# A change to a kernel

A Trainium2 kernel in raw Bass. Each change is traced through the code before it is run; then its result is given, and at the end why.

## The kernel

This version passes the check below. Parts that the changes do not touch are left out, as marked.

~~~python
from contextlib import ExitStack
import concourse.bass as bass
from concourse import mybir
ALU = mybir.AluOpType
ACT = mybir.ActivationFunctionType
F32 = mybir.dt.float32
AX_X = mybir.AxisListType.X
P = 128
CH = 512
N_STATE = 16
DPT = P // N_STATE
QUAD = 32
NQ = P // QUAD
KPQ = QUAD // DPT
TPB = NQ * KPQ
EPS = 1e-5
class Norm:
    FREE = 2
    def __init__(self, nc, sb, sem, k, xT):
        self.nc, self.avg, self.eps, self.xT = nc, k["avg"], k["eps"], xT
        self.z, self.zc, self.rstd = sb("norm_z", [P, 2, CH]), sb("norm_zc", [P, 2, CH]), sb("norm_rstd", [P, CH])
# ... lines 22 to 24 left out
        self.zc_ready = sem("norm_zc_ready")
# ... lines 26 to 28 left out
        self.rstd_ready = sem("norm_rstd_ready")
        self.x_ready = sem("norm_x_ready")
    def add_residual(self, dve, c, half, out_ps, bias=0.0):
# ... lines 32 to 46 left out
    def centre(self, dve, c, bank):
# ... lines 48 to 51 left out
        for half in range(2):
            self.nc.vector.tensor_tensor(self.zc[:, half], src[:, half], bank,
                                         ALU.subtract).then_inc(self.zc_ready, 1)
    def square(self, act, c):
        act.wait_ge(self.zc_ready, c * 2 + 4)
        self.nc.scalar.activation(self.sq[:], self.zc[:], ACT.Square).then_inc(self.sq_ready, 1)
# ... lines 58 to 62 left out
    def deviation(self, act, c, bank):
# ... lines 64 to 67 left out
        self.nc.scalar.activation(self.rstd[:], self.rstd[:], ACT.Exp, scale=-0.5).then_inc(self.rstd_ready, 1)
    def scale(self, dve, c):
        dve.wait_ge(self.rstd_ready, c + 2)
        at = c % (self.xT.shape[2] // CH)
        for half in range(2):
            self.nc.vector.tensor_tensor(self.xT[:, half, bass.ts(at, CH)], self.zc[:, half], self.rstd[:], ALU.mult
                                         ).then_inc(self.x_ready, 1)
# ... lines 75 to 77 left out
def layer0(nc, xT, k, wa, wb, next_weights):
    T = xT.shape[2]
    NCH = T // CH
    NT = 2 * TPB
# ... lines 82 to 85 left out
    REP, AB, HR, HC, RING = 2, 4, 4, 8, 3
# ... lines 87 to 96 left out
    ORDER = ("mean_a", "var_a", "logits", "turn", "proj0", "back", "proj1", "proj2", "mean_b", "var_b")
    with ExitStack() as ctx:
        def sb(name, shape, dt=F32):
            return ctx.enter_context(nc.sbuf_tensor("ab_" + name, shape, dt))
        def sem(name):
            return ctx.enter_context(nc.semaphore("ab_" + name))
# ... lines 103 to 117 left out
        b_rep = sb("b_rep", [P, 2, CH])
        c_rep = sb("c_rep", [P, 2, CH])
# ... lines 120 to 123 left out
        carry = sb("carry", [P, NT])
        hc = sb("hc", [P, HC, CH])
        za, zb, zc = sb("za", [P, 2, CH]), sb("zb", [P, 2, CH]), sb("zc", [P, 2, CH])
# ... lines 127 to 156 left out
        v_ready = sem("v_ready")
        drive_ready = sem("drive_ready")
        h_ready = sem("h_ready")
# ... lines 160 to 197 left out
        def is_int(c, *values):
            return isinstance(c, int) and c in values
# ... lines 200 to 207 left out
        def item(i, name):
            if not isinstance(i, int):
                return i * len(ORDER) - 6 + ORDER.index(name)
            before = 3 + sum(has(j, m) for j in range(i) for m in ORDER)
# ... lines 212 to 286 left out
        def _(pe):
# ... lines 288 to 296 left out
            def replicate(c, n):
# ... lines 298 to 300 left out
                pe.wait_ge(h_ready, c * NT + n + 1 + AB - REP)
                nc.tensor.matmul(rep_ps[n % REP][:], sel_rep[:, j % 2 * KPQ + kk, :], xa[:, 2 * m + j // 2, :],
                                 start=True, stop=True).then_inc(rep_ready, 1)
            def add_states(c, n):
# ... lines 305 to 307 left out
                pe.wait_ge(hc_ready, c * NT + n + 1 + HR)
# ... lines 309 to 436 left out
        def _(act):
# ... lines 438 to 448 left out
            def high_a(c, m):
                act.wait_ge(x_loaded, (c * 2 + m + 1) * 32)
                if positive(c):
                    act.wait_ge(rep_ready, (c - 1) * NT + TPB * (m + 1))
                nc.scalar.copy(xa[:, 2 * m:2 * m + 2, :], raw_x[:]).then_inc(xa_high, 1)
            def decay_of(c, s, n):
                if n == 0:
                    act.wait_ge(step_ready, c + 1)
                act.wait_ge(h_ready, c * NT + n + 1)
                nc.scalar.activation(decay[:, n % AB, :], step[:, s, :], ACT.Exp,
                                     scale=a_cols[:, n:n + 1]).then_inc(decay_ready, 1)
# ... lines 460 to 471 left out
            def activate(i, n, g):
# ... lines 473 to 480 left out
                nc.scalar.activation(tanh[:], gate_ps[:], ACT.Tanh, scale=0.5).then_inc(tanh_ready, 1)
# ... lines 482 to 489 left out
            def deviation_exp(done, c):
                act.wait_ge(done, c * 2 + 1)
                nc.scalar.activation(work_ps[:], work_ps[:], ACT.Exp, scale=-0.5).then_inc(done, 1)
            def iteration(i, s):
                for n in range(STEPS):
# ... lines 495 to 507 left out
                    if n == Q_SQUARE_A and has(i, "var_a"):
                        act.wait_ge(zca_ready, i * 2)
                        nc.scalar.activation(za[:], zc[:], ACT.Square).then_inc(sqa_ready, 1)
# ... lines 511 to 513 left out
                    if n == Q_LOGITS and has(i, "logits"):
# ... lines 515 to 517 left out
                        nc.scalar.copy(xb[0][:, 1 - s], xT[:, :, cols(i - 1)]).then_inc(xb_high, 1)
# ... lines 519 to 537 left out
                    if has(i, "proj0"):
                        if n in Q_SPREAD:
                            j = Q_SPREAD.index(n)
                            if j == 0:
                                act.wait_ge(hc_ready, i * NT + HR)
# ... lines 543 to 545 left out
                    if n == Q_SQUARE_B and has(i, "var_b"):
                        act.wait_ge(zcb_ready, (i - 1) * 2)
                        nc.scalar.activation(zb[:], zc[:], ACT.Square).then_inc(sqb_ready, 1)
# ... lines 549 to 567 left out
        def _(pool):
# ... lines 569 to 574 left out
            def weigh_state(c, s, n):
                pool.wait_ge(h_ready, c * NT + n + 1 + AB)
                pool.wait_ge(y_ready, c * NT + n + 1)
# ... lines 578 to 594 left out
            def iteration(i, s):
                for n in range(STEPS):
# ... lines 597 to 599 left out
                    if n == 2 and below(i, NCH):
                        pool.wait_ge(hc_ready, i * NT + n + HR)
                        low_a(i, 1)
                    if n == Q_SPREAD[0] + 2 and has(i, "proj0"):
                        pool.wait_ge(hc_ready, i * NT + n + HR)
# ... lines 605 to 621 left out
        def _(dve):
            def scaled_input(c, s, n):
                if n == 0:
                    dve.wait_ge(work_left, 1 if is_int(c, 0) else item(c - 1, "proj0") + 1)
                dve.wait_ge(rep_ready, c * NT + n + 1)
                nc.vector.scalar_tensor_tensor(out=rep_ps[n % REP][:], in0=rep_ps[n % REP][:],
                                               scalar=inv_a[:, n:n + 1], in1=b_rep[:, s, :],
                                               op0=ALU.mult, op1=ALU.mult).then_inc(v_ready, 1)
            def driving(c, n):
                dve.wait_ge(v_ready, c * NT + n + 1)
                dve.wait_ge(decay_ready, c * NT + n + 1)
# ... lines 633 to 635 left out
            def scan(c, n):
                dve.wait_ge(drive_ready, c * NT + n + 1)
                dve.wait_ge(hc_ready, c * NT + n + 1)
                if n % NQ == 0:
                    dve.wait_ge(carry_ready, c * (NT // NQ) + n // NQ + 1)
                nc.vector.tensor_tensor_scan(out=h[:, n % HR, :], data0=decay[:, n % AB, :],
                                             data1=rep_ps[n % REP][:], initial=carry[:, n:n + 1],
                                             op0=ALU.mult, op1=ALU.add).then_inc(h_ready, 1)
            def keep_last_states(c, n):
                dve.wait_ge(h_ready, c * NT + n + NQ + AB)
                nc.vector.reduce_max(carry[:, n:n + NQ], h[:, n % HR:n % HR + NQ, CH - 1:CH], axis=AX_X
                                     ).then_inc(carry_ready, 1)
            def residual_a(c, m):
                dve.wait_ge(y_ready, c * NT + TPB * (m + 1) + HC)
                nc.vector.tensor_tensor(za[:, m], xT[:, m, cols(c)], y_ps[:], ALU.add).then_inc(za_ready, 1)
            def gated_input(g):
                dve.wait_ge(tanh_ready, g + 1)
                nc.vector.scalar_tensor_tensor(out=tanh[:], in0=tanh[:], scalar=1.0, in1=gate_ps[:],
                                               op0=ALU.add, op1=ALU.mult).then_inc(gated_ready, 1)
            def gate_times_up(i, n, g):
# ... lines 656 to 659 left out
                nc.vector.scalar_tensor_tensor(out=up_ps[:], in0=up_ps[:], scalar=raw_d[:, slot, D + 1:D + 2],
                                               in1=tanh[:], op0=ALU.add, op1=ALU.mult).then_inc(prod_ready, 1)
# ... lines 662 to 675 left out
            def scale(c, done):
                for half in range(2):
                    nc.vector.tensor_tensor(xT[:, half, cols(c)], zc[:, half], work_ps[:], ALU.mult
                                            ).then_inc(done, 1)
# ... lines 680 to 694 left out
            def share(i):
# ... lines 696 to 698 left out
                for b in range(BPC):
                    nc.vector.tensor_scalar(w_c[:, b, 0:NE], rest[:, b, :], total[:, b:b + 1], None, ALU.mult
                                            ).then_inc(route, 1)
            def iteration(i, s):
                for n in range(STEPS):
                    g = expert_at(i, n)
                    tile = n < NT and below(i, NCH)
# ... lines 706 to 719 left out
                    if n == Q_SCALE_A and has(i, "var_a"):
                        dve.wait_ge(deva_ready, i * 2)
                        scale(i - 1, xa_done)
# ... lines 723 to 728 left out
                    if n == Q_RES0 and below(i, NCH):
                        if not is_int(i, 0):
                            dve.wait_ge(work_ready, item(i, "var_a") + 1)
                        residual_a(i, 0)
                    if n == Q_RES_B and not is_int(i, 0, 1):
# ... lines 734 to 736 left out
                    if n == Q_SCALE_B and has(i, "var_b"):
                        dve.wait_ge(devb_ready, (i - 1) * 2)
                        scale(i - 2, xb_done)
                        dve.wait_ge(xb_done, (i - 1) * 2)
                        dve.sem_inc(work_left, 1)
            def centre_a(i):
                dve.wait_ge(work_ready, item(i, "mean_a") + 1)
                for half in range(2):
                    nc.vector.tensor_tensor(zc[:, half], za[:, half], work_ps[:], ALU.subtract
# ... lines 746 to 748 left out
            def centre_b(i):
# ... lines 750 to 752 left out
                for half in range(2):
                    nc.vector.tensor_tensor(zc[:, half], zb[:, half], work_ps[:], ALU.subtract
# ... lines 755 to 760 left out
            nc.vector.memset(carry[:], 0.0)
# ... lines 762 to 764 left out
            dve.sem_inc(h_ready, AB)
            dve.sem_inc(carry_ready, NT // NQ)
            over_chunks(dve, NCH, lambda c, s, first, last: iteration(c, s))
            iteration(NCH, 0)
            iteration(NCH + 1, 1)
class ScanWeights:
    LOADS = 7 * 16
    def __init__(self, nc, ctx, w):
        D, DI = 2 * P, w["out_w"].shape[0]
        NM, RANK = DI // P, w["dt_w"].shape[0]
        def sb(name, shape):
            return ctx.enter_context(nc.sbuf_tensor("c_" + name, shape, F32))
        in_w = sb("in_w", [P, 2, 2 * DI])
        x_w = sb("x_w", [P, NM, P])
        dt_w = sb("dt_w", [RANK, DI])
# ... lines 780 to 782 left out
        a_cols = sb("a_cols", [P, N_STATE * NM])
# ... lines 784 to 795 left out
def layer1_scan(nc, xT, k, w, weights):
    T = xT.shape[2]
    NCH = T // CH
    DI = w["out_w"].shape[0]
    NM = DI // P
    RANK = w["dt_w"].shape[0]
    TAPS = w["conv_w"].shape[2]
    HALO = TAPS - 1
    PAIR = 2
    PAIRS = NM // PAIR
    NU = N_STATE * PAIRS
# ... lines 807 to 812 stand in the diff
            return ctx.enter_context(nc.sbuf_tensor("c_" + name, shape, dt))
        def sem(name):
            return ctx.enter_context(nc.semaphore("c_" + name))
        y_ps = [ctx.enter_context(nc.psum_tensor(f"c_y_ps{i}", [P, CH], F32)) for i in range(PAIR)]
# ... lines 817 to 839 stand in the diff
        const_ready = sem("const_ready")
        x_ready = sem("x_ready")
        x_left = sem("x_left")
        halo_ready = sem("halo_ready")
# ... lines 844 to 848 left out
        b_low = sem("b_low")
        dtp_ready = sem("dtp_ready")
        dtp_left = sem("dtp_left")
        dt_ready = sem("dt_ready")
# ... lines 853 to 858 stand in the diff
        h_ready = sem("h_ready")
        carry_ready = sem("carry_ready")
        hc_ready = sem("hc_ready")
        y_ready = sem("y_ready")
# ... lines 863 to 870 left out
        zc_ready = sem("zc_ready")
        sq_ready = sem("sq_ready")
        var_ready = sem("var_ready")
        rstd_ready = sem("rstd_ready")
        scaled = sem("scaled")
        block = ctx.enter_context(nc.Block())
        LOADS = ScanWeights.LOADS
        CONSTS = 7
        def is_int(c, *values):
            return isinstance(c, int) and c in values
        @block.sync
# ... lines 882 to 901 stand in the diff
        def _(pe):
            def project_x(r, m):
                if m == 0:
                    if is_int(r, 1):
                        pe.wait_ge(dtp_left, NM)
                    elif not is_int(r, 0):
# ... lines 908 to 914 stand in the diff
                for half in range(2):
                    done = nc.tensor.matmul(out[:], in_w[:, half, m * P:(m + 1) * P], xT[:, half, bass.ts(r, CH)],
                                            start=(half == 0), stop=(half == 1))
                done.then_inc(x_ready, 1)
            def convolve(r, m, taps):
# ... lines 920 to 925 left out
                out = (bank_a, bank_b)[m % 2]
# ... lines 927 to 931 left out
            def project_u(r, s, ms):
                if ms[0] == 0:
                    pe.wait_ge(cv_left, (r + 1) * NM)
                    pe.wait_ge(u_ready, r + 1)
                for m in ms:
                    done = nc.tensor.matmul(bank_b[:], x_w[:, m, :], u[:, s, m, :],
                                            start=(m == 0), stop=(m == NM - 1))
                if ms[-1] == NM - 1:
                    done.then_inc(xd_ready, 1)
            def project_dt(r, m):
                if m == 0:
                    pe.wait_ge(xd_left, r * 2 + 2)
                elif m == 1:
                    if not is_int(r, 0, 1):
# ... lines 946 to 950 left out
                out = (bank_b, bank_a)[m % 2]
                nc.tensor.matmul(out[:], dt_w[:, m * P:(m + 1) * P], x_dbl[0:RANK, :],
                                 start=True, stop=True).then_inc(dtp_ready, 1)
            def project_gate(c, m, first, last):
# ... lines 955 to 957 left out
                elif m == 1:
                    pe.wait_ge(zc_ready, (c + 1) * 2)
                else:
                    pe.wait_ge(gp_left, c * NM + 1 if m == 2 else c * NM + 3)
                out = (bank_a, bank_b, bank_a, bank_a)[m]
                i = NM + m
                for half in range(2):
                    done = nc.tensor.matmul(out[:], in_w[:, half, i * P:(i + 1) * P], xT[:, half, bass.ts(c, CH)],
                                            start=(half == 0), stop=(half == 1))
                done.then_inc(gp_ready, 1)
            def project_out(c, half, ms, last):
                if half == 0 and ms[0] == 0:
# ... lines 970 to 973 left out
                if half == 1 and ms[0] == 0:
                    pe.wait_ge(z_ready, c * 2 + 1)
                for m in ms:
                    if half == 0 and m % PAIR == 0:
                        pe.wait_ge(gated, c * PAIRS + m // PAIR + 1)
                    done = nc.tensor.matmul(bank_a[:], out_w[:, m, half * P:(half + 1) * P], gate[:, m, :],
                                            start=(m == 0), stop=(m == NM - 1))
                if ms[-1] == NM - 1:
                    done.then_inc(out_ready, 1)
            def mean(c):
# ... lines 984 to 986 left out
                src = z[:] if c >= 0 else xT[:, :, bass.ts(NCH - 1, CH)]
                nc.tensor.matmul(bank_b[:], k["avg"], src[:, 0], start=True, stop=False)
                nc.tensor.matmul(bank_b[:], k["avg"], src[:, 1], start=False, stop=True).then_inc(mean_ready, 1)
            def variance(c):
                pe.wait_ge(sq_ready, c + 2)
                pe.wait_ge(gp_left, (c + 1) * NM + 2)
                nc.tensor.matmul(bank_b[:], k["avg"], z[:, 0], start=True, stop=False)
                nc.tensor.matmul(bank_b[:], k["avg"], z[:, 1], start=False, stop=True).then_inc(var_ready, 1)
# ... lines 995 to 1003 stand in the diff
                if n == 0 and not (is_int(c, 0) and pair == 0):
                    pe.wait_ge(skip_ready, c * NM + pair * PAIR)
                pe.wait_ge(hc_ready, c * NU + q + 1 + HR)
                for m in range(PAIR):
                    done = nc.tensor.matmul(y_ps[m][:], k["ident"], hc[:, q % HC, m, :],
                                            start=(n == 0), stop=(n == N_STATE - 1))
                done.then_inc(y_ready, 1)
            def chunk(c, s, first, last):
# ... lines 1012 to 1018 stand in the diff
                        add_states(c, q - 2)
                    elif q < 2 and not first:
                        add_states(c - 1, NU + q - 2)
                    if not last:
                        if q < 4:
                            project_x(r, q)
                        elif q < 12:
                            convolve(r, (q - 4) // 2, ((0, 1), (2, 3))[q % 2])
                        elif q in (14, 15):
                            project_u(r, t, ((0, 1), (2, 3))[q % 2])
                        elif 18 <= q < 22:
                            project_dt(r, q - 18)
                    if not first:
                        if q in (12, 13):
                            project_out(c - 1, 0, ((0, 1), (2, 3))[q % 2], last)
                        elif q in (16, 17):
# ... lines 1035 to 1041 stand in the diff
                    if q in (23, 24, 25, 27):
                        project_gate(c, (23, 24, 25, 27).index(q), first, last)
                    if q >= 2 and (q - 2) % N_STATE == 0:
                        add_states(c, q - 2)
            pe.wait_ge(loaded, LOADS)
# ... lines 1047 to 1055 left out
            spread_b(0, 0, 0)
# ... lines 1057 to 1062 left out
        def _(act):
            def leave_x(r, m):
                act.wait_ge(x_ready, r * NM + m + 1)
                act.wait_ge(halo_ready, r + 1)
                nc.scalar.copy(xin[:, m, HALO:], (bank_a, bank_b)[m % 2][:]).then_inc(x_left, 1)
            def leave_conv(r, s, m):
                act.wait_ge(cv_ready, r * NM + m + 1)
                if not is_int(r, 0, 1) and m % PAIR == 0:
                    act.wait_ge(gated, (r - 2) * PAIRS + m // PAIR + 1)
                nc.scalar.activation(u[:, s, m, :], (bank_a, bank_b)[m % 2][:], ACT.Identity,
# ... lines 1073 to 1079 left out
            def leave_x_dbl(r, s):
                act.wait_ge(xd_ready, r + 1)
                if not is_int(r, 0):
                    act.wait_ge(c_stored, r * 16)
                    act.wait_ge(b_low, r)
                nc.scalar.copy(b_parts[RANK:, s, :], bank_b[RANK:, :]).then_inc(xd_left, 1)
                nc.scalar.copy(x_dbl[:], bank_b[:]).then_inc(xd_left, 1)
            def leave_dt(r, s, m):
                act.wait_ge(dtp_ready, r * NM + m + 1)
                if m == 0 and not is_int(r, 0, 1):
                    act.wait_ge(dtu_ready, (r - 1) * PAIRS)
                nc.scalar.activation(dt[:, s, m, :], (bank_b, bank_a)[m % 2][:], ACT.Identity,
                                     bias=dt_b[:, m:m + 1]).then_inc(dtp_left, 1)
            def softplus(r, s, pair, pairs):
                ms = slice(pair * PAIR, (pair + pairs) * PAIR)
                act.wait_ge(dtp_left, r * NM + (pair + pairs) * PAIR)
                nc.scalar.activation(dt[:, s, ms], dt[:, s, ms], ACT.Softplus).then_inc(dt_ready, pairs)
            def leave_gate(c, m):
                act.wait_ge(gp_ready, c * NM + m + 1)
                if m == 0 and not is_int(c, 0):
                    act.wait_ge(out_ready, c * 2)
                nc.scalar.copy(gate[:, m, :], (bank_a, bank_b, bank_a, bank_a)[m][:]).then_inc(gp_left, 1)
            def activate_gate(c):
                act.wait_ge(gp_left, (c + 1) * NM)
                nc.scalar.activation(gate[:], gate[:], ACT.Silu).then_inc(gate_ready, 1)
            def square(c):
                act.wait_ge(zc_ready, c * 2 + 4)
                nc.scalar.activation(z[:], zc[:], ACT.Square).then_inc(sq_ready, 1)
            def deviation(c):
# ... lines 1109 to 1115 stand in the diff
            def chunk(c, s, first, last):
                r, t = c + 1, 1 - s
                for q in range(NU):
                    pair, n = q // N_STATE, q % N_STATE
                    if n == 0:
                        act.wait_ge(dt_ready, c * PAIRS + pair + 1)
                    for i in (q * PAIR, q * PAIR + 1):
                        m = pair * PAIR + i % PAIR
                        act.wait_ge(h_ready, c * NT + i + 1)
                        nc.scalar.activation(decay[:, i % DEC, :], dt[:, s, m, :], ACT.Exp,
                                             scale=a_cols[:, n * NM + m:n * NM + m + 1]).then_inc(decay_ready, 1)
                    if q >= HR:
                        keep_last_states(c, q - HR)
                    elif not first:
                        keep_last_states(c - 1, NU - HR + q)
                    if q == 0 and not first:
                        leave_gate(c - 1, 3)
                        activate_gate(c - 1)
                    if not last:
                        if 5 <= q < 9:
                            leave_x(r, q - 5)
                        elif q in (10, 12, 14, 16):
                            leave_conv(r, t, (q - 10) // 2)
                        elif q == 17:
                            keep_halo(r)
                            activate_u(r, t)
                        elif q == 20:
                            leave_x_dbl(r, t)
                        elif 23 <= q < 27:
                            leave_dt(r, t, q - 23)
                    if q == 26 and not last:
                        softplus(r, t, 0, PAIRS)
# ... lines 1148 to 1154 left out
            nc.scalar.activation(a_cols[:], a_cols[:], ACT.Exp).then_inc(a_exp, 1)
# ... lines 1156 to 1173 left out
        def _(pool):
            def pair_of(pair):
                return slice(pair * PAIR, (pair + 1) * PAIR)
            def low(r, s):
                pool.wait_ge(xd_left, r * 2 + 2)
                nc.gpsimd.tensor_tensor(b_parts[BLO:, s, :], x_dbl[BLO:, :], b_parts[BLO:, s, :].bitcast(F32),
                                        ALU.subtract).then_inc(b_low, 1)
                pool.wait_ge(b_low, r + 1)
            def weigh_input(r, s, pair):
# ... lines 1183 to 1194 stand in the diff
                    pool.wait_ge(c_loaded[q % BC], (c * (NU // BC) + q // BC + 1) * 16)
                    pool.wait_ge(h_ready, c * NT + (q + 1) * PAIR + DEC)
                    pool.wait_ge(y_ready, c * NU + q + 1)
# ... lines 1198 to 1206 stand in the diff
                            pool.wait_ge(hc_ready, c * NU + q + 1 + HR)
# ... lines 1208 to 1213 stand in the diff
            apply_gate(NCH - 1, 1, 0)
            apply_gate(NCH - 1, 1, 1)
        @block.vector
        def _(dve):
            def product(c, s, q):
# ... lines 1219 to 1244 stand in the diff
                    at = pair * PAIR + m
                    nc.vector.scalar_tensor_tensor(out=u[:, s, at, :], in0=u[:, s, at, :],
                                                   scalar=d_skip[:, at:at + 1], in1=y_ps[m][:],
                                                   op0=ALU.mult, op1=ALU.add).then_inc(skip_ready, 1)
            def residual(c, half):
                dve.wait_ge(out_ready, c * 2 + half + 1)
                if half == 0:
                    dve.wait_ge(var_ready, c + 1)
                x = xT[:, half, bass.ts(c, CH)]
                nc.vector.tensor_tensor(x if c == NCH - 1 else z[:, half], x, bank_a[:], ALU.add
                                        ).then_inc(z_ready, 1)
# ... lines 1256 to 1273 stand in the diff
                    if not first:
                        if q == 2:
                            skip(c - 1, 1 - s, 1)
                        if q == 15:
                            residual(c - 1, 0)
                        if q == 18:
# ... lines 1280 to 1287 stand in the diff
            nc.vector.memset(carry[:], 0.0).then_inc(const_ready, 1)
            for m in range(NM):
                for j in range(TAPS):
                    done = nc.vector.tensor_scalar(conv_diag[:, m, j, :], k["ident"], conv_w[:, m, j:j + 1], None,
                                                   ALU.mult)
            done.then_inc(const_ready, 1)
            nc.vector.memset(b_parts[0:RANK].bitcast(F32), 0.0).then_inc(const_ready, 1)
            nc.vector.memset(sel_b[0:RANK].bitcast(F32), 0.0).then_inc(const_ready, 1)
            for rows in (slice(RANK, BLO), slice(BLO, P)):
                one = k["ident"][rows, rows.start:rows.start + N_STATE]
                nc.vector.tensor_copy(sel_b[rows], one.unsqueeze(2).broadcast_to([BLO - RANK, N_STATE, P])
                                      ).then_inc(const_ready, 1)
            dve.wait_ge(a_exp, 1)
            nc.vector.tensor_scalar(a_cols[:], a_cols[:], -1.0, None, ALU.mult).then_inc(const_ready, 1)
            dve.wait_ge(const_ready, CONSTS)
            dve.sem_inc(h_ready, DEC)
# ... lines 1304 to 1309 left out
def layer1_experts(nc, xT, k, w):
    T = xT.shape[2]
    NCH = T // CH
# ... lines 1313 to 1318 left out
    NU = E * GROUPS
    NADD = NU - GROUPS
    HM, UP, EO, PR, WR = 8, 3, 2, 4, 8
    PAIRS = NU // 2
# ... lines 1323 to 1327 left out
    def small(c, u):
        if c + 1 < NCH:
# ... lines 1330 to 1332 left out
            for at, i in ((U_LOGITS, LOGITS), (U_TURN, TURN), (U_BACK, BACK)):
                if u == at:
# ... lines 1335 to 1346 left out
    for c in range(NCH):
        for u in range(PAIRS):
# ... lines 1349 to 1353 left out
    with ExitStack() as ctx:
        def is_int(c, *values):
            return isinstance(c, int) and c in values
        def sb(name, shape, dt=F32):
            return ctx.enter_context(nc.sbuf_tensor("d_" + name, shape, dt))
        def sem(name):
            return ctx.enter_context(nc.semaphore("d_" + name))
        up_ps = [ctx.enter_context(nc.psum_tensor(f"d_up{i}", [P, 2, CH], F32)) for i in range(UP)]
        ring = [ctx.enter_context(nc.psum_tensor(f"d_ring{i}", [P, CH], F32)) for i in range(2)]
        w_dram = nc.dram_tensor("d_w_scratch", (2, GROUPS, HPG, E, CH), F32, kind="Internal").ap()
# ... lines 1364 to 1411 left out
        norm = Norm(nc, sb, sem, k, xT)
        ROUTE, PICKS = 11, 7
        NSPLIT = 6
        def bank(kind, c, i=0):
# ... lines 1416 to 1419 left out
        def _(sp):
# ... lines 1421 to 1448 left out
            def store_out(c):
                sp.wait_ge(norm.x_ready, c * 2 + 4)
                sp.dma_start(k["out"][:, :, bass.ts(c, CH)], xT[:, :, bass.ts(c, CH)]).then_inc(k["stored"], 16)
# ... lines 1452 to 1457 left out
        def _(pe):
            def take(kind, c, i=0):
                at = number[kind, c, i]
                if at >= 2:
                    kind, c, i = ring_uses[at - 2]
# ... lines 1463 to 1466 left out
                    elif kind == "mean":
                        pe.wait_ge(norm.zc_ready, c * 2 + 4)
# ... lines 1469 to 1480 left out
            def product(c, s, i):
                take("item", c, i)
                work_ps = bank("item", c, i)
                if HEAD0 <= i < LOGITS:
                    pe.wait_ge(high_ready, c * GROUPS + (i - HEAD0) // HPG + 1)
                    pe.wait_ge(low_ready, c * GROUPS + (i - HEAD0) // HPG + 1)
                elif i == LOGITS:
                    pe.wait_ge(head_ready, (c + 1) * HEADS)
                if i < HEAD0:
                    for half in range(2):
                        last = nc.tensor.matmul(work_ps[:], heads_w[:, half, i * P:(i + 1) * P],
                                                xT[:, half, bass.ts(c, CH)],
                                                start=(half == 0), stop=(half == 1))
                elif i < LOGITS:
                    g, j = (i - HEAD0) // HPG, (i - HEAD0) % HPG
                    for part in range(2):
                        last = nc.tensor.matmul(work_ps[:], sel[:, j, part, :], parts[:, g, part, :],
                                                start=(part == 0), stop=(part == 1))
                elif i == LOGITS:
                    for g in range(HEADS):
                        last = nc.tensor.matmul(work_ps[:], emb[:, g, :], heads[:, s, g, :],
                                                start=(g == 0), stop=(g == HEADS - 1))
                elif i == TURN:
                    pe.wait_ge(logit_kept, c + 1)
                    for b in range(BPC):
                        last = nc.tensor.transpose(work_ps[:, b * P:(b + 1) * P], logit[:, b * P:(b + 1) * P],
                                                   k["ident"])
                else:
                    pe.wait_ge(route, (c + 1) * ROUTE)
                    for b in range(BPC):
                        last = nc.tensor.transpose(
                            work_ps[:, b * P:(b + 1) * P],
                            probs[:, b * HEADS:(b + 1) * HEADS, :].rearrange("p g e -> p (g e)"), k["ident"])
                last.then_inc(work_ready, 1)
# ... lines 1515 to 1590 left out
        def _(act):
# ... lines 1592 to 1598 left out
            def exp(c):
                act.wait_ge(route, c * ROUTE + 2)
                nc.scalar.activation(probs[:], probs[:], ACT.Exp).then_inc(exp_ready, 1)
# ... lines 1602 to 1780 left out
def build(nc, d, T):
    with ExitStack() as ctx:
        def sb(name, shape):
            return ctx.enter_context(nc.sbuf_tensor(name, shape, F32))
        xT = sb("xT", [P, 2, T])
# ... lines 1786 to 1793 left out
        with ExitStack() as scan_ctx:
            of_scan = {n[2:]: a for n, a in d.items() if n.startswith("c_")}
            weights = ScanWeights(nc, scan_ctx, of_scan)
            with ExitStack() as spread_ctx:
                sel_sum = spread_ctx.enter_context(nc.sbuf_tensor("sel_sum", [P, KPQ, QUAD], F32))
                k["sel_sum"] = sel_sum
                with nc.Block() as block:
# ... lines 1801 to 1804 left out
                    def _(sp):
                        x = d["xT"].rearrange("(h p) t -> p h t", p=P)
                        sp.dma_start(xT[:, :, 0:2 * CH], x[:, :, 0:2 * CH]).then_inc(loaded, 16)
# ... lines 1808 to 1810 left out
                        sp.dma_start(xT[:, :, 2 * CH:], x[:, :, 2 * CH:]).then_inc(rest_loaded, 16)
# ... lines 1812 to 1816 left out
def kernel(**inputs):
# ... lines 1818 to 1821 left out
    T = inputs["L0_attn_sequence"].shape[1]
# ... lines 1823 to 1883 left out
~~~

## The check

Each version is built for the chip and then run in the instruction-level simulator with its race detector on. The run must end, and the outputs must be finite and agree with the reference within bounds. A version can fail by a data race, a semaphore race, a deadlock, NaN or inf, wrong values, a read of memory that it has not written, or a refusal by the build. The simulator fills memory that was never written with NaN and refuses most reads of bytes that still belong to an earlier tile. The race detector takes semaphore waits and drains, with what follows from them, as order. Queue order serves between TensorE's matmuls and transposes, except in the row-tile case below; on another engine it does not order a compute instruction's write after an earlier compute instruction's read, whatever the distance. It also counts as data races, when nothing orders them, two engines on one PSUM bank and 32-partition quadrant, reads included; two matmuls from different row tiles of one tiling mode into one bank and quadrant; and two Pool instructions in which different Q7 cores both read or both write the same 16 partitions, the cores being counted from each operand's start partition. A wait on an engine's compute instruction covers its earlier compute instructions. Most reads of SBUF or PSUM bytes last written under another tensor's name are refused, padding included.

## Change 1, to the kernel above

~~~diff
--- before.py
+++ after.py
@@ -807,6 +807,11 @@
     NT = NU * PAIR
     DEC, HR, HC, BC, BR = 8, 4, 4, 4, 2
     BLO = P - 2 * N_STATE
+    OWN_N = (5, 10, 15)
+    OWN = [pair * N_STATE + n for pair in range(PAIRS) for n in OWN_N]
+    SPREAD = [q for q in range(NU) if q not in OWN]
+    NS = len(SPREAD)
+    LEAD = 4
     F32R = mybir.dt.float32r
     with ExitStack() as ctx:
         def sb(name, shape, dt=F32):
@@ -817,23 +822,26 @@
         b_ps = [ctx.enter_context(nc.psum_tensor(f"c_b_ps{i}", [P, CH], F32)) for i in range(BR)]
         v_ps = [ctx.enter_context(nc.psum_tensor(f"c_v_ps{i}", [P, CH], F32)) for i in range(PAIR)]
         bank_a, bank_b = [ctx.enter_context(nc.psum_tensor(f"c_work_{i}", [P, CH], F32)) for i in "ab"]
-        c_dram = nc.dram_tensor("c_c_scratch", (2, N_STATE, CH), F32, kind="Internal").ap()
+        c_dram = nc.dram_tensor("c_bc_scratch", (2, 2, N_STATE, CH), F32, kind="Internal").ap()
         in_w, x_w, dt_w, out_w, conv_w, vecs, a_cols, loaded = weights.all
         conv_b, dt_b, d_skip = vecs[:, 0], vecs[:, 1], vecs[:, 2]
         xin = sb("xin", [P, NM, HALO + CH])
         u = sb("u", [P, 2, NM, CH])
         gate = sb("gate", [P, NM, CH])
         dt = sb("dt", [P, 2, NM, CH])
-        dtu = sb("dtu", [P, 2, NM, CH])
+        dtu = sb("dtu", [P, NM, CH])
         x_dbl = sb("x_dbl", [P, CH])
         b_parts = sb("b_parts", [P, 2, CH], F32R)
         sel_b = sb("sel_b", [P, N_STATE, P], F32R)
         conv_diag = sb("conv_diag", [P, NM, TAPS, P])
         c_rep = sb("c_rep", [P, BC, CH])
+        b_rep = sb("b_rep", [P, len(OWN_N), CH])
+        v_own = sb("v_own", [P, PAIR, CH])
         decay = sb("decay", [P, DEC, CH])
         h = sb("h", [P, HR, PAIR, CH])
         hc = sb("hc", [P, HC, PAIR, CH])
         carry = sb("carry", [P, NT])
+        rstd = sb("rstd", [P, CH])
         z = sb("z", [P, 2, CH])
         zc = sb("zc", [P, 2, CH])
         a_exp = sem("a_exp")
@@ -853,6 +861,8 @@
         dtu_ready = sem("dtu_ready")
         c_stored = sem("c_stored")
         c_loaded = [sem(f"c_loaded{i}") for i in range(BC)]
+        b_loaded = [sem(f"b_loaded{i}") for i in range(len(OWN_N))]
+        own_ready = sem("own_ready")
         b_ready = sem("b_ready")
         decay_ready = sem("decay_ready")
         v_ready = sem("v_ready")
@@ -882,20 +892,30 @@
         def _(sp):
             def store_c(r, s):
                 sp.wait_ge(xd_left, r * 2 + 2)
-                sp.dma_start(c_dram[s], x_dbl[RANK + N_STATE:RANK + 2 * N_STATE, :]).then_inc(c_stored, 16)
+                sp.dma_start(c_dram[s], x_dbl[RANK:RANK + 2 * N_STATE, :]).then_inc(c_stored, 16)
+            def spread_own(c, s, j):
+                sp.wait_ge(c_stored, c * 16 + 16)
+                if not is_int(c, 0):
+                    sp.wait_ge(own_ready, (c - 1) * len(OWN) + len(OWN_N) + j + 1)
+                sp.dma_start(b_rep[:, j], c_dram[s, 0, OWN_N[j]:OWN_N[j] + 1, :].broadcast_to([P, CH])
+                             ).then_inc(b_loaded[j], 16)
             def spread(c, s, q):
                 if q == 0:
                     sp.wait_ge(c_stored, c * 16 + 16)
                 if not (is_int(c, 0) and q < BC):
                     sp.wait_ge(hc_ready, c * NU + q - BC + 1 + HR)
                 n = q % N_STATE
-                sp.dma_start(c_rep[:, q % BC], c_dram[s, n:n + 1, :].broadcast_to([P, CH])
+                sp.dma_start(c_rep[:, q % BC], c_dram[s, 1, n:n + 1, :].broadcast_to([P, CH])
                              ).then_inc(c_loaded[q % BC], 16)
             def chunk(c, s, first, last):
                 for q in range(NU):
                     spread(c, s, q)
+                    if first and q < len(OWN_N):
+                        spread_own(0, 0, q)
                     if q == 23 and not last:
                         store_c(c + 1, 1 - s)
+                    if q - NU + len(OWN_N) >= 0 and not last:
+                        spread_own(c + 1, 1 - s, q - NU + len(OWN_N))
             store_c(0, 0)
             over_chunks(sp, NCH, chunk)
         @block.tensor
@@ -908,7 +928,7 @@
                         pe.wait_ge(gp_left, (r - 1) * NM)
                 elif m == 1:
                     if not is_int(r, 0, 1):
-                        pe.wait_ge(scaled, (r - 1) * 2)
+                        pe.wait_ge(rstd_ready, (r - 1) * 2)
                 else:
                     pe.wait_ge(x_left, r * NM + m - 1)
                 out = (bank_a, bank_b)[m % 2]
@@ -995,9 +1015,10 @@
             def spread_b(c, s, q):
                 if q == 0:
                     pe.wait_ge(b_low, c + 1)
-                if not (is_int(c, 0) and q < BR):
-                    pe.wait_ge(v_ready, c * NT + (q - BR + 1) * PAIR)
-                nc.tensor.matmul(b_ps[q % BR][:], sel_b[:, q % N_STATE, :], b_parts[:, s, :],
+                at = c * NS + SPREAD.index(q)
+                if at >= BR:
+                    pe.wait_ge(v_ready, (at - BR + 1) * PAIR)
+                nc.tensor.matmul(b_ps[at % BR][:], sel_b[:, q % N_STATE, :], b_parts[:, s, :],
                                  start=True, stop=True).then_inc(b_ready, 1)
             def add_states(c, q):
                 pair, n = q // N_STATE, q % N_STATE
@@ -1012,7 +1033,8 @@
                 r, t = c + 1, 1 - s
                 for q in range(NU):
                     if q + 1 < NU:
-                        spread_b(c, s, q + 1)
+                        if q + 1 in SPREAD:
+                            spread_b(c, s, q + 1)
                     elif not last:
                         spread_b(r, t, 0)
                     if q >= 2 and (q - 2) % N_STATE != 0:
@@ -1035,7 +1057,7 @@
                             project_out(c - 1, 1, ((0, 1), (2, 3))[q % 2], last)
                     if q == 22:
                         if last:
-                            pe.wait_ge(scaled, c * 2)
+                            pe.wait_ge(rstd_ready, c * 2)
                         mean(c - 1)
                     if q == 26:
                         variance(c - 1)
@@ -1109,7 +1131,8 @@
                 act.wait_ge(var_ready, c + 2)
                 nc.scalar.activation(bank_b[:], bank_b[:], ACT.Ln, bias=k["eps"]).then_inc(rstd_ready, 1)
                 act.wait_ge(rstd_ready, c * 2 + 3)
-                nc.scalar.activation(bank_b[:], bank_b[:], ACT.Exp, scale=-0.5).then_inc(rstd_ready, 1)
+                act.wait_ge(scaled, c + 1)
+                nc.scalar.activation(rstd[:], bank_b[:], ACT.Exp, scale=-0.5).then_inc(rstd_ready, 1)
             def keep_last_states(c, q):
                 act.wait_ge(h_ready, c * NT + (q + 1) * PAIR + DEC)
                 nc.scalar.copy(carry[:, q * PAIR:(q + 1) * PAIR], h[:, q % HR, :, CH - 1]).then_inc(carry_ready, 1)
@@ -1183,12 +1206,31 @@
                 ms = pair_of(pair)
                 pool.wait_ge(dt_ready, r * PAIRS + pair + 1)
                 pool.wait_ge(u_ready, r + 1)
-                nc.gpsimd.tensor_tensor(dtu[:, s, ms], dt[:, s, ms], u[:, s, ms], ALU.mult).then_inc(dtu_ready, 1)
+                if not is_int(r, 0):
+                    spread_before = sum(q < (pair + 1) * N_STATE for q in SPREAD)
+                    pool.wait_ge(v_ready, ((r - 1) * NS + spread_before) * PAIR)
+                nc.gpsimd.tensor_tensor(dtu[:, ms], dt[:, s, ms], u[:, s, ms], ALU.mult).then_inc(dtu_ready, 1)
             def apply_gate(c, s, pair):
                 ms = pair_of(pair)
                 pool.wait_ge(skip_ready, c * NM + (pair + 1) * PAIR)
                 pool.wait_ge(gate_ready, c + 1)
                 nc.gpsimd.tensor_tensor(gate[:, ms], gate[:, ms], u[:, s, ms], ALU.mult).then_inc(gated, 1)
+            def scale(c):
+                pool.wait_ge(rstd_ready, c * 2 + 4)
+                pool.wait_ge(zc_ready, c * 2 + 4)
+                nc.gpsimd.tensor_tensor(xT[:, :, bass.ts(c % NCH, CH)], zc[:],
+                                        rstd[:].unsqueeze(1).broadcast_to([P, 2, CH]), ALU.mult).then_inc(scaled, 1)
+            def own_product(c, s, q):
+                pair, at = q // N_STATE, OWN.index(q)
+                pool.wait_ge(b_loaded[at % len(OWN_N)], c * 16 + 16)
+                pool.wait_ge(dtu_ready, c * PAIRS + pair + 1)
+                if at > 0:
+                    pool.wait_ge(h_ready, c * NT + (OWN[at - 1] + 1) * PAIR + DEC)
+                elif not is_int(c, 0):
+                    pool.wait_ge(h_ready, (c - 1) * NT + (OWN[-1] + 1) * PAIR + DEC)
+                nc.gpsimd.tensor_tensor(v_own[:], dtu[:, pair_of(pair)],
+                                        b_rep[:, at % len(OWN_N)].unsqueeze(1).broadcast_to([P, PAIR, CH]),
+                                        ALU.mult).then_inc(own_ready, 1)
             def chunk(c, s, first, last):
                 r, t = c + 1, 1 - s
                 for q in range(NU):
@@ -1198,9 +1240,11 @@
                     nc.gpsimd.tensor_tensor(hc[:, q % HC], h[:, q % HR],
                                             c_rep[:, q % BC].unsqueeze(1).broadcast_to([P, PAIR, CH]),
                                             ALU.mult).then_inc(hc_ready, 1)
-                    if q in (4, 6) and not first:
-                        apply_gate(c - 1, t, (q - 4) // 2)
-                    if q == 9:
+                    if q + LEAD in OWN:
+                        own_product(c, s, q + LEAD)
+                    if q in (3, 8) and not first:
+                        apply_gate(c - 1, t, (3, 8).index(q))
+                    if q == 13:
                         weigh_input(c, s, 1)
                     if not last:
                         if q == 18:
@@ -1208,6 +1252,8 @@
                             low(r, t)
                         if q == 29:
                             weigh_input(r, t, 0)
+                    if q == 31:
+                        scale(c - 1)
             pool.sem_inc(hc_ready, HR)
             low(0, 0)
             over_chunks(pool, NCH, chunk)
@@ -1219,26 +1265,33 @@
                 pair, n = q // N_STATE, q % N_STATE
                 if n == 0:
                     dve.wait_ge(dtu_ready, c * PAIRS + pair + 1)
-                dve.wait_ge(b_ready, c * NU + q + 1)
+                at = c * NS + SPREAD.index(q)
+                dve.wait_ge(b_ready, at + 1)
+                before = c * NU + q - 1 if q == 0 or q - 1 in SPREAD else c * NU + q - 2
                 for m in range(PAIR):
-                    dve.wait_ge(h_ready, c * NT + q * PAIR + m + 1 + DEC - PAIR)
-                    nc.vector.tensor_tensor(v_ps[m][:], dtu[:, s, pair * PAIR + m, :], b_ps[q % BR][:],
+                    dve.wait_ge(h_ready, before * PAIR + m + 1 + DEC)
+                    nc.vector.tensor_tensor(v_ps[m][:], dtu[:, pair * PAIR + m, :], b_ps[at % BR][:],
                                             ALU.mult).then_inc(v_ready, 1)
             def scan(c, q, m):
                 i = q * PAIR + m
-                dve.wait_ge(v_ready, c * NT + i + 1)
+                if q in OWN:
+                    v = v_own[:, m, :]
+                    dve.wait_ge(own_ready, c * len(OWN) + OWN.index(q) + 1)
+                else:
+                    v = v_ps[m][:]
+                    dve.wait_ge(v_ready, (c * NS + SPREAD.index(q)) * PAIR + m + 1)
                 dve.wait_ge(decay_ready, c * NT + i + 1)
                 if m == 0:
                     dve.wait_ge(hc_ready, c * NU + q + 1)
                     dve.wait_ge(carry_ready, c * NU + q + 1 + NU - HR)
                 nc.vector.tensor_tensor_scan(out=h[:, q % HR, m, :], data0=decay[:, i % DEC, :],
-                                             data1=v_ps[m][:], initial=carry[:, i:i + 1],
+                                             data1=v, initial=carry[:, i:i + 1],
                                              op0=ALU.mult, op1=ALU.add).then_inc(h_ready, 1)
             def first_input():
                 ms = slice(0, PAIR)
                 dve.wait_ge(dt_ready, 1)
                 dve.wait_ge(u_ready, 1)
-                nc.vector.tensor_tensor(dtu[:, 0, ms], dt[:, 0, ms], u[:, 0, ms], ALU.mult).then_inc(dtu_ready, 1)
+                nc.vector.tensor_tensor(dtu[:, ms], dt[:, 0, ms], u[:, 0, ms], ALU.mult).then_inc(dtu_ready, 1)
             def skip(c, s, pair):
                 dve.wait_ge(y_ready, c * NU + (pair + 1) * N_STATE + HC)
                 for m in range(PAIR):
@@ -1256,18 +1309,14 @@
             def centre(c):
                 dve.wait_ge(mean_ready, c + 2)
                 if c >= 0:
-                    dve.wait_ge(scaled, (c + 1) * 2)
+                    dve.wait_ge(scaled, c + 1)
                 for half in range(2):
                     src = z[:, half] if c >= 0 else xT[:, half, bass.ts(NCH - 1, CH)]
                     nc.vector.tensor_tensor(zc[:, half], src, bank_b[:], ALU.subtract).then_inc(zc_ready, 1)
-            def scale(c):
-                dve.wait_ge(rstd_ready, c * 2 + 4)
-                for half in range(2):
-                    nc.vector.tensor_tensor(xT[:, half, bass.ts(c % NCH, CH)], zc[:, half], bank_b[:], ALU.mult
-                                            ).then_inc(scaled, 1)
             def chunk(c, s, first, last):
                 for q in range(NU):
-                    product(c, s, q)
+                    if q in SPREAD:
+                        product(c, s, q)
                     scan(c, q, 0)
                     if q == 18:
                         skip(c, s, 0)
@@ -1280,8 +1329,6 @@
                             residual(c - 1, 1)
                     if q == 23:
                         centre(c - 1)
-                    if q == 30:
-                        scale(c - 1)
                     scan(c, q, 1)
             dve.wait_ge(loaded, LOADS)
             nc.vector.memset(xin[:, :, 0:HALO], 0.0).then_inc(halo_ready, 1)
~~~

### Trace

1. Hunks in order.
   - Constants: `OWN_N=(5,10,15)`, so OWN=[5,10,15,21,26,31], NS=26, `LEAD=4`.
   - Buffers: `c_dram` becomes (2,2,16,CH). `dtu` drops to one slot. `b_rep`, `v_own` and `rstd` are new.
   - Semaphores: `b_loaded[3]` and `own_ready` are new.
   - SP: `store_c` writes 32 rows; `spread_own` is added.
   - PE: `scaled` waits become `rstd_ready`; `spread_b` is numbered over SPREAD.
   - ACT: the last Exp writes SBUF `rstd` after a wait on `scaled`.
   - Pool: `weigh_input` gains a `v_ready` wait; `scale` and `own_product` are added; gate and weigh steps move.
   - DVE: `product` runs only for SPREAD, `scan` picks its source, `scale` is removed, `centre` waits `scaled, c + 1`.

2. Rows of B and C. `broadcast_to([BLO - RANK, N_STATE, P])` serves rows RANK..BLO and BLO..P alike. BLO=96, so RANK=64. B is x_dbl rows 64-79 and C rows 80-95. `x_dbl[RANK:RANK + 2 * N_STATE]` fills c_dram[s,0] with B and c_dram[s,1] with C, and the two reads use 0 and 1 respectively. The store pairs a (2,16,512) destination with a [32,512] source: equal element order and count, the source stepping partitions in dim 0 alone. Whether the builder insists on equal shapes is not printed, and the Trainium skill does not say; some doubt of a refusal remains.

3. Is a c_dram slot overwritten while being read? `store_c(r)` is issued in chunk r-1 at q=23. The B reads of chunk r-2 were awaited by Pool through `b_loaded`. `spread_own(r-1,j)` waits `own_ready` at (r-2)*6+4+j, issued at q=29..31 of chunk r-2, before that store. The C reads go through `hc_ready`. Ordered. Reading after the store waits `c_stored` at the full 16 per store, which is the completion rule the Trainium skill's DMA page gives.

4. `b_rep` reuse. Slot j serves at=j and at=j+3 (the same n, the other pair). The reload for chunk c+1 waits c*6+4+j, so product at=j+3 is complete. For j=2 that is at=5, issued by Pool at q=27; SP at q=31 needs hc(27), so Pool reaches it. No cycle. Each `b_loaded[j]` has one DMA in flight, and Pool has waited for the previous one before `own_ready` rises, so the counts are unambiguous.

5. `v_own` has a single buffer. Pool q=1,6,11,17,22,27 makes own q=5,10,15,21,26,31. The write for q=10 waits h_ready c*64+(5+1)*2+8, meaning both halves of scan 5. In the next chunk at=0 waits (c-1)*64+64+8, meaning scan 31. `scan` waits own_ready c*6+index+1. Does scan 5 starve? It needs hc(1) anyway, and the product directly follows it on Pool.

6. `dtu` single slot. `weigh_input(r,t,0)` at Pool q=29 waits v_ready ((r-1)*26+13)*2, because q<16 holds 13 SPREAD members: all pair 0 products. For pair 1 the wait is r*26*2. Pool queue order does not order its own write after its own earlier read, so the own products need a path as well. Own q=15 → scan 15 waits `own_ready` → Pool's hc(15) waits `h_ready`, before q=29. For pair 1, own q=31 → scan 31 → hc(31), before q=13 of the next chunk. Both close. Is pair 1 ready for its first own product? It is written at Pool q=13 and own q=21 is made at Pool q=17. DVE product 16 waits `dtu_ready` for a Pool instruction behind hc(13) only; scans 0..15 supply that.

7. `v_ps` and `b_ps`. Product q=0, c=0 waits 7 then 8, met by the initial 8. q=11 takes before=9, q=16 takes 14, q=6 takes 4. q=0 in later chunks uses previous q=31, later than the true reader 30, and already issued. PE waits (at-1)*2: products up to at-2 are done, exactly the previous user of the bank. `spread_b` at q+1=31 is skipped, then next chunk's 0 gets at=r*26; `b_ready` counts match. `if at >= BR` compares a possibly symbolic value, but `if c >= 0` in `mean` already does that kind of comparison with c-1, and its truth for c≥1 is the wanted one.

8. Norm in chunk c. bank_b: mean, subtract, variance, Ln in place, then Exp into rstd. PE's next use is project_x m=1 waiting rstd_ready c*2, i.e. deviation(c-2) finished (deviation(-1) gives 2). The last chunk waits the same before mean. `rstd` overwrite waits scaled c+1, i.e. scale(c-1). `zc` overwrite waits the same, and that scale waited `rstd_ready`, hence ACT's Square read too. Pool touches only SBUF: zc, rstd, xT; the broadcast form equals the one used for c_rep.

9. xT hazards. scale(c) writes chunk c after rstd_ready → var_ready → PE, so project_gate(c) reads are done; zc_ready covers DVE's residual read. What of scale(-1), writing chunk NCH-1 at Pool q=31 of chunk 0, against project_x(NCH-1), whose `scaled` wait vanished? For r=3 in PE chunk 2, `add_states(1,30)` precedes project_x and waits a chunk 1 hc instruction, issued by Pool after scale(-1); a wait covers earlier ones. Only NCH=3 (r=2 in chunk 1, with hc waits stopping at (0,30)) would lack it. T is not printed; an odd chunk count of three looks unlikely.

10. Pool start partitions. `low` starts at 96 and its core mapping differs from full-height operands. Its wait on hc(18) covers own at q=17 and weigh at 13, and a `b_low` wait follows it. Closed.

11. Gate moves. apply_gate pair 0 at Pool q=3 needs skip from DVE q=18 earlier; pair 1 at q=8 needs the DVE q=2 skip, which needs PE q=1. project_out at PE q=12 still finds `gated`. Pool scale at q=31 waits for ACT's deviation; its call position is left out, but the old DVE scale at q=30 needed it by then. ACT's new wait is on scale(c-1), one chunk back. No cycle.

12. Space with DI=512: weights 16752 plus scan buffers 158000 is 174752 bytes, net growth 4096. xT at T=4096 adds 32768, giving 207520, plus about 1 KiB of constants, below about 208 KiB. T=2048 is far below.

13. Weighing: no certain fault is met. The riskiest new access is Pool's scale(-1) write into xT chunk NCH-1, closed by `pe.wait_ge(hc_ready, c * NU + q + 1 + HR)` when NCH is at least 4. Remaining doubt lies in the chunk count and the store's unequal shapes. The forecast is a pass.

Verdict before the run: it passes the check (chance of passing: 80 in 100).

### Result

The version passed the check.

## Why change 1 passed

A near version failed with a data race:

~~~text
RaceCondition: Serialization hazard (Pool instruction with Q7 core 6 reading SBUF partitions 96-111 then Pool instruction with Q7 core 0 reading SBUF partitions 96-111): the earlier instruction is Pool instruction #1101 and engine Pool is only synchronized with Pool instructions through #1100 when the current instruction issues; two Q7 cores both reading, or both writing, the same 16 SBUF partitions at the same time can corrupt data and hang the Pool engine (seen on trn2 hardware). Make the Pool engine wait for the earlier instruction's completion before it issues the current one.
Earlier instruction:
[cut]
~~~

From that version to this one (the hunks that bear on the fault; 8 others are left out):

~~~diff
--- before.py
+++ after.py
@@ -808,5 +808,5 @@
     DEC, HR, HC, BC, BR = 8, 4, 4, 4, 2
     BLO = P - 2 * N_STATE
-    OWN_N = (6, 13)
+    OWN_N = (5, 10, 15)
     OWN = [pair * N_STATE + n for pair in range(PAIRS) for n in OWN_N]
     SPREAD = [q for q in range(NU) if q not in OWN]
@@ -1236,7 +1243,7 @@
                     if q + LEAD in OWN:
                         own_product(c, s, q + LEAD)
-                    if q in (4, 6) and not first:
-                        apply_gate(c - 1, t, (4, 6).index(q))
-                    if q == 11:
+                    if q in (3, 8) and not first:
+                        apply_gate(c - 1, t, (3, 8).index(q))
+                    if q == 13:
                         weigh_input(c, s, 1)
                     if not last:
~~~

The place most easily broken is `low(r, t)` at Pool q = 18. Its operands `x_dbl[BLO:, :]` and `b_parts[BLO:, s, :]` start at partition 96, so core 0 takes partitions 96-111. Core 6 takes them in every full-height Pool instruction. The rule comes from the message and the check: different cores must not both read, or both write, those partitions without a wait.

The wait before it is `pool.wait_ge(hc_ready, c * NU + q + 1 + HR)`. It reaches exactly the `hc` product of q = 18 and covers all earlier Pool instructions. It covers nothing issued between that product and `low`.

In the near version `OWN_N = (6, 13)` gives OWN = 6, 13, 22, 29, and `if q + LEAD in OWN` fires at q = 2, 9, 18, 25. At q = 18 `own_product` lies between the awaited `hc` product and `low`. That fits the message: core 6 then core 0, with Pool synchronised only through #1100 while the earlier instruction is #1101. #1101 is likely that `own_product`; the message does not name the line.

With `OWN_N = (5, 10, 15)` the calls fall at q = 1, 6, 11, 17, 22, 27. None is at 18, so the wait covers the last Pool instruction before `low`. The `b_low` wait inside `low` orders what follows.

On a chip. No chip run of this version is shown, and a pass in the simulator leaves that open.

The trace in hindsight. The forecast was right. Step 10 decided the real risk: "Its wait on hc(18) covers own at q=17 and weigh at 13". Own calls recount to q = 1, 6, 11, 17, 22, 27, the gates to 3 and 8, the weigh to 13, so nothing stands between `hc`(18) and `low`. Step 13 ranked `scale(-1)` as riskiest instead. The result settles step 2's doubt about the unequal store shapes, and that no race arises in the chunk count used. NCH = 3 is not run, as far as is printed. Step 9 guessed at the chunk count; steps 8 and 11 rest on a left-out ACT call position; step 12 rests on an assumed T and constants total.

To carry over. When Pool work is added or moved in a loop that also has a Pool instruction starting at another partition, list every Pool instruction between the one its wait reaches and that instruction, at that exact loop index. A single full-height operation slipping in there breaks the order.
